# Re-timing the hand-over from the attention phase to the routed expert phase: scatter, attention output, expert bias and table scheduling, scratch placement, an early activation table load and early expert weights

A Trainium2 kernel in raw Bass, reviewed for correctness before it was run.

## The reference

~~~python
import numpy as np
import jax
import jax.numpy as jnp
def _softmax(x, axis=-1):
    return jax.nn.softmax(x, axis=axis)
def _gelu(x):
    return jax.nn.gelu(x, approximate=True)
def _silu(x):
    return jax.nn.silu(x)
def _sigmoid(x):
    return jax.nn.sigmoid(x)
def _layernorm(x, axis=-1, eps=1e-05):
    m = jnp.mean(x, axis=axis, keepdims=True)
    v = jnp.var(x, axis=axis, keepdims=True)
    return (x - m) / jnp.sqrt(v + eps)
def _scatter_add(tgt, idx, src, axis=0):
    return tgt.at[idx].add(src)
def _segment_sum(src, seg, n):
    return jax.ops.segment_sum(src, seg, n)
kernel_name = 'mk_early_fusion_d1_tok_img512_r4_ea23ac'
def setup_inputs(seed: int=0):
    np.random.seed(seed)
    _w = jnp.asarray
    def _rec_inputs():
        import jax
        import jax.numpy as jnp
        _rk = jax.random.key(seed)
        x = -0.000356955 + 1 * jax.random.normal(jax.random.fold_in(_rk, 1), (32, 3, 224, 224), jnp.float32)
        txt = 0.0185972 + 1.43333 * jax.random.normal(jax.random.fold_in(_rk, 2), (32, 77, 128), jnp.float32)
        return (x, txt)
    x, txt = _rec_inputs()
    def _L0_tok_setup():
        import jax, jax.numpy as jnp
        import numpy as np
        key = jax.random.key(seed)
        k1, k2, k3 = jax.random.split(key, 3)
        B, C, H, W = (128, 3, 224, 224)
        E, p = (128, 16)
        K = C * p * p
        img = jax.random.normal(k1, (B, C, H, W), dtype=jnp.float32)
        w = jax.random.normal(k2, (E, K), dtype=jnp.float32) * (1.0 / np.sqrt(K))
        b = jax.random.normal(k3, (E,), dtype=jnp.float32)
        return {'img': img, 'w': w, 'b': b, 'patch_size': p}
    _L0_tok_all = _L0_tok_setup()
    _L0_tok_in = {k: v for k, v in _L0_tok_all.items() if k in ('w', 'b')}
    del _L0_tok_all
    def _L0_attn_setup():
        import jax, jax.numpy as jnp
        import numpy as np
        CHUNK = 64
        THETA = 10000.0
        def rope2d(x):
            b, h, n, d = x.shape
            pad = -n % CHUNK
            if pad:
                x = jnp.pad(x, ((0, 0), (0, 0), (0, pad), (0, 0)))
            c = (n + pad) // CHUNK
            x = x.reshape(b, h, c, CHUNK, d)
            inv = 1.0 / THETA ** (jnp.arange(0, d, 4, dtype=jnp.float32) / d)
            fl = jnp.arange(CHUNK, dtype=jnp.float32)[:, None] * inv[None, :]
            cos_l, sin_l = (jnp.cos(fl), jnp.sin(fl))
            fc = jnp.arange(c, dtype=jnp.float32)[:, None] * inv[None, :]
            cos_c, sin_c = (jnp.cos(fc)[:, None, :], jnp.sin(fc)[:, None, :])
            x1, x2, x3, x4 = jnp.split(x, 4, axis=-1)
            r1 = x1 * cos_l - x2 * sin_l
            r2 = x1 * sin_l + x2 * cos_l
            r3 = x3 * cos_c - x4 * sin_c
            r4 = x3 * sin_c + x4 * cos_c
            out = jnp.concatenate([r1, r2, r3, r4], axis=-1).reshape(b, h, c * CHUNK, d)
            return out[:, :, :n]
        key = jax.random.key(seed)
        ks = jax.random.split(key, 6)
        dim, heads = (128, 8)
        b, n = (2, 512)
        s = 0.02
        return {'x': jax.random.normal(ks[0], (b, n, dim), dtype=jnp.float32), 'w_qkv': jax.random.normal(ks[1], (3 * dim, dim), dtype=jnp.float32) * s, 'b_qkv': jnp.zeros((3 * dim,), dtype=jnp.float32), 'w_pre': jax.random.normal(ks[2], (heads, heads), dtype=jnp.float32) * 0.3, 'w_post': jax.random.normal(ks[3], (heads, heads), dtype=jnp.float32) * 0.3, 'w_out': jax.random.normal(ks[4], (dim, dim), dtype=jnp.float32) * s, 'b_out': jnp.zeros((dim,), dtype=jnp.float32)}
    _L0_attn_all = _L0_attn_setup()
    _L0_attn_in = {k: v for k, v in _L0_attn_all.items() if k in ('w_qkv', 'b_qkv', 'w_pre', 'w_post', 'w_out', 'b_out')}
    del _L0_attn_all
    def _L0_ffn_setup():
        import jax, jax.numpy as jnp
        import numpy as np
        EPS = 1e-05
        TOP_K = 2
        def layer_norm(x, g, b):
            m = x.mean(-1, keepdims=True)
            v = ((x - m) ** 2).mean(-1, keepdims=True)
            return (x - m) / jnp.sqrt(v + EPS) * g + b
        key = jax.random.key(seed)
        ks = jax.random.split(key, 8)
        B, S, D, E, H = (8, 128, 128, 8, 512)
        x = jax.random.normal(ks[0], (B, S, D), dtype=jnp.float32)
        Wg = jax.random.normal(ks[1], (D, E), dtype=jnp.float32) * 0.02
        W1 = jax.random.normal(ks[2], (E, D, H), dtype=jnp.float32) * 0.02
        b1 = jnp.zeros((E, H), dtype=jnp.float32)
        W2 = jax.random.normal(ks[3], (E, H, D), dtype=jnp.float32) * 0.02
        b2 = jnp.zeros((E, D), dtype=jnp.float32)
        ln_g = jnp.ones((D,), dtype=jnp.float32)
        ln_b = jnp.zeros((D,), dtype=jnp.float32)
        out_g = jnp.ones((D,), dtype=jnp.float32)
        out_b = jnp.zeros((D,), dtype=jnp.float32)
        return {'x': x, 'Wg': Wg, 'W1': W1, 'b1': b1, 'W2': W2, 'b2': b2, 'ln_g': ln_g, 'ln_b': ln_b, 'out_g': out_g, 'out_b': out_b}
    _L0_ffn_all = _L0_ffn_setup()
    _L0_ffn_in = {k: v for k, v in _L0_ffn_all.items() if k in ('Wg', 'W1', 'b1', 'W2', 'b2', 'ln_g', 'ln_b', 'out_g', 'out_b')}
    del _L0_ffn_all
    return {'x': x, 'txt': txt, 'L0_tok_w': _L0_tok_in['w'], 'L0_tok_b': _L0_tok_in['b'], 'L0_attn_w_qkv': _L0_attn_in['w_qkv'], 'L0_attn_b_qkv': _L0_attn_in['b_qkv'], 'L0_attn_w_pre': _L0_attn_in['w_pre'], 'L0_attn_w_post': _L0_attn_in['w_post'], 'L0_attn_w_out': _L0_attn_in['w_out'], 'L0_attn_b_out': _L0_attn_in['b_out'], 'L0_ffn_Wg': _L0_ffn_in['Wg'], 'L0_ffn_W1': _L0_ffn_in['W1'], 'L0_ffn_b1': _L0_ffn_in['b1'], 'L0_ffn_W2': _L0_ffn_in['W2'], 'L0_ffn_b2': _L0_ffn_in['b2'], 'L0_ffn_ln_g': _L0_ffn_in['ln_g'], 'L0_ffn_ln_b': _L0_ffn_in['ln_b'], 'L0_ffn_out_g': _L0_ffn_in['out_g'], 'L0_ffn_out_b': _L0_ffn_in['out_b']}
def reference(x, txt, L0_tok_w, L0_tok_b, L0_attn_w_qkv, L0_attn_b_qkv, L0_attn_w_pre, L0_attn_w_post, L0_attn_w_out, L0_attn_b_out, L0_ffn_Wg, L0_ffn_W1, L0_ffn_b1, L0_ffn_W2, L0_ffn_b2, L0_ffn_ln_g, L0_ffn_ln_b, L0_ffn_out_g, L0_ffn_out_b):
    import jax
    import jax.numpy as jnp
    def _L0_tok_ref(img, w, b, patch_size):
        import jax, jax.numpy as jnp
        import numpy as np
        B, C, H, W = img.shape
        p = patch_size
        Hp, Wp = (H // p, W // p)
        S = Hp * Wp
        patches = img.reshape(B, C, Hp, p, Wp, p)
        patches = patches.transpose(0, 2, 4, 1, 3, 5).reshape(B, S, C * p * p)
        out = jnp.einsum('bsk,ek->bse', patches, w) + b
        return out
    def _L0_attn_ref(x, w_qkv, b_qkv, w_pre, w_post, w_out, b_out):
        import jax, jax.numpy as jnp
        import numpy as np
        CHUNK = 64
        THETA = 10000.0
        def rope2d(x):
            b, h, n, d = x.shape
            pad = -n % CHUNK
            if pad:
                x = jnp.pad(x, ((0, 0), (0, 0), (0, pad), (0, 0)))
            c = (n + pad) // CHUNK
            x = x.reshape(b, h, c, CHUNK, d)
            inv = 1.0 / THETA ** (jnp.arange(0, d, 4, dtype=jnp.float32) / d)
            fl = jnp.arange(CHUNK, dtype=jnp.float32)[:, None] * inv[None, :]
            cos_l, sin_l = (jnp.cos(fl), jnp.sin(fl))
            fc = jnp.arange(c, dtype=jnp.float32)[:, None] * inv[None, :]
            cos_c, sin_c = (jnp.cos(fc)[:, None, :], jnp.sin(fc)[:, None, :])
            x1, x2, x3, x4 = jnp.split(x, 4, axis=-1)
            r1 = x1 * cos_l - x2 * sin_l
            r2 = x1 * sin_l + x2 * cos_l
            r3 = x3 * cos_c - x4 * sin_c
            r4 = x3 * sin_c + x4 * cos_c
            out = jnp.concatenate([r1, r2, r3, r4], axis=-1).reshape(b, h, c * CHUNK, d)
            return out[:, :, :n]
        b, n, dim = x.shape
        heads = w_pre.shape[0]
        d = dim // heads
        scale = d ** (-0.5)
        qkv = x @ w_qkv.T + b_qkv
        q, k, v = jnp.split(qkv, 3, axis=-1)
        def to_heads(t):
            return t.reshape(b, n, heads, d).transpose(0, 2, 1, 3)
        q, k, v = (to_heads(q), to_heads(k), to_heads(v))
        q = rope2d(q)
        k = rope2d(k)
        logits = jnp.einsum('bhid,bhjd->bhij', q, k) * scale
        logits = jnp.einsum('bhij,gh->bgij', logits, w_pre)
        attn = jax.nn.softmax(logits, axis=-1)
        attn = jnp.einsum('bhij,gh->bgij', attn, w_post)
        out = jnp.einsum('bhij,bhjd->bhid', attn, v)
        out = out.transpose(0, 2, 1, 3).reshape(b, n, dim)
        return out @ w_out.T + b_out
    def _L0_ffn_ref(x, Wg, W1, b1, W2, b2, ln_g, ln_b, out_g, out_b):
        import jax, jax.numpy as jnp
        import numpy as np
        EPS = 1e-05
        TOP_K = 2
        def layer_norm(x, g, b):
            m = x.mean(-1, keepdims=True)
            v = ((x - m) ** 2).mean(-1, keepdims=True)
            return (x - m) / jnp.sqrt(v + EPS) * g + b
        xn = layer_norm(x, ln_g, ln_b)
        logits = jnp.einsum('bsd,de->bse', xn, Wg)
        probs = jax.nn.softmax(logits, axis=-1)
        top_p, top_i = jax.lax.top_k(probs, TOP_K)
        conf = top_p / top_p.sum(-1, keepdims=True)
        h = jax.nn.gelu(jnp.einsum('bsd,edh->bseh', xn, W1) + b1)
        o = jnp.einsum('bseh,ehd->bsed', h, W2) + b2
        sel = jnp.take_along_axis(o, top_i[..., None], axis=2)
        combined = jnp.einsum('bskd,bsk->bsd', sel, conf)
        return layer_norm(x + combined, out_g, out_b)
    h = _L0_tok_ref(x, L0_tok_w, L0_tok_b, 16)
    h = jnp.concatenate([h, txt], axis=1)
    h = h + _L0_attn_ref(_layernorm(h, axis=-1), L0_attn_w_qkv, L0_attn_b_qkv, L0_attn_w_pre, L0_attn_w_post, L0_attn_w_out, L0_attn_b_out)
    h = h + _L0_ffn_ref(_layernorm(h, axis=-1), L0_ffn_Wg, L0_ffn_W1, L0_ffn_b1, L0_ffn_W2, L0_ffn_b2, L0_ffn_ln_g, L0_ffn_ln_b, L0_ffn_out_g, L0_ffn_out_b)
    return h
_drawn_inputs = setup_inputs
def setup_inputs(seed=0):
    import zlib
    import numpy as np
    out = dict(_drawn_inputs(seed))
    spreads = {'L0_attn_b_qkv': (0.0, 0.57),
     'L0_attn_b_out': (0.0, 0.1),
     'L0_ffn_b1': (0.0, 0.8),
     'L0_ffn_b2': (0.0, 0.282),
     'L0_ffn_ln_g': (1.0, 0.6),
     'L0_ffn_ln_b': (0.0, 0.7),
     'L0_ffn_out_g': (1.0, 0.2),
     'L0_ffn_out_b': (0.0, 0.1)}
    factors = {'L0_attn_w_qkv': 3.04,
     'L0_attn_w_pre': 8.0,
     'L0_attn_w_post': 2.973,
     'L0_ffn_W1': 3.331,
     'L0_ffn_W2': 3.109}
    for name, (base, spread) in spreads.items():
        noise = np.random.default_rng([zlib.crc32(name.encode()), seed]).standard_normal(out[name].shape)
        drawn = base * np.exp(spread * noise) if base else spread * noise
        out[name] = jnp.asarray(drawn.astype(out[name].dtype))
    for name, factor in factors.items():
        out[name] = (out[name] * factor).astype(out[name].dtype)
    return out
~~~

## The kernel before

This version passed the check below.

Parts that the change does not touch are left out, as marked.

~~~python
import numpy as np
import concourse.bass as bass
from concourse import mybir
from contextlib import ExitStack
B, C, IMG, P16 = 32, 3, 224, 16
HP = IMG // P16
TXT, D, NH, DH = 77, 128, 8, 16
NE, FH = 8, 512
NPATCH = HP * HP
N = NPATCH + TXT
R = NPATCH // 2
NT = 3
NV = N + N % 2
NP = NT * R
FULL = N // 128
RT = N - FULL * 128
NR = 2
HR = NH // NR
RM = HR * RT
MQ = FULL * 128
NU = NH + 1
NW = N + N % 2
AC = NU + NR
KP = 128
QP = C * P16 * P16 // KP
FC = FH // 128
EPS = 1e-5
ROW = D + 2 * NE
TT = 256
TH = TT // 128
REGION = B * N + TT
TILES = (2 * B * N + NE * (TT - 1)) // TT
TILES += -TILES % 4
DUMMY = NE * REGION
EB = 4
UP = 4
UE = 8
SMALL = {
# ... lines 39 to 60 left out
def early_fusion_kernel(nc, x, txt, w_tok, w_qkvr, small_in, w1, b2, w2, rope, tail, tiota,
# ... lines 62 to 64 left out
    ALU, ACT, AX = mybir.AluOpType, mybir.ActivationFunctionType, mybir.AxisListType
    ctx = ExitStack()
    with ctx:
        def sb(name, shape, dt=f32):
            return ctx.enter_context(nc.sbuf_tensor(name, shape, dt))
        def sem(name):
            return ctx.enter_context(nc.semaphore(name))
        small = sb("small", list(small_in.shape))
        part, at = {}, 0
        for name, (rows_, shape) in SMALL.items():
# ... lines 75 to 79 left out
            at += size
        (bqk, bv, wpre, wpostc, wpost, wout, bout, btok, wgate, lng, lnb, outg, outb, idn, sumb, b1c, iot, cst, trf, own,
         fold) = (part[name] for name in SMALL)
        wtok = sb("wtok", [KP, QP, D])
# ... lines 84 to 88 left out
        xhi, xlo = (rounded_[:, 4 * FH + 2 * i * TT:4 * FH + 2 * (i + 1) * TT].rearrange("p (u n) -> p u n", u=2)
                    for i in range(2))
        w2s = sb("w2s", [128, NE * FC * D])
        b2hl = sb("b2hl", [128, NE * D], f32r)
        cosT = sb("cosT", [D, 2, NP])
# ... lines 94 to 97 left out
        BW = NE * D // 128
# ... lines 99 to 102 left out
        trb = sb("trb", [R, 2, R], bf16)
        stage = sb("stage", [128, 2, 2048])
        arena = sb("arena", [128, HP * IMG])
        xt = arena[:, 0:2 * QP * NPATCH].rearrange("p (u q n) -> p u q n", u=2, q=QP)
        H0 = sb("H0", [R, NT, D])
        HB = sb("HB", [R, 2, NT, D])
# ... lines 109 to 120 left out
        QR = 4
        qs = sb("qs", [D, QR, MQ])
        qrf = sb("qrf", [D, NH, RT])
        VP = sb("VP", [128, 2, NH, FULL, D])
        VR = sb("VR", [RM, 2, NR, D])
# ... lines 126 to 128 left out
        E = sb("E", [128, EB, 2, NW])
        ER = sb("ER", [RM, 2, NW])
        EK = sb("EK", [128, NR, 2, HR, RT])
        EO = sb("EO", [RM, 2, NR, HR, RT])
        AT = sb("AT", [128, NH, FULL, N])
        ATR = sb("ATR", [RM, NR, N])
# ... lines 135 to 155 left out
        mk = sb("mk", [R, 2, NT, NE])
        cm = sb("cm", [R, 2, NT, NE])
        ms = sb("ms", [R, NT, NE])
        msb = sb("msb", [R, NT, NE], bf16)
        dd = sb("dd", [R, NT, NE])
        tokb = sb("tokb", [R, NT, NE])
        base = sb("base", [R, NE])
        ps_ = sb("pos", [R, NT, NE])
        sl = sb("sl", [R, 2, NT, NE])
        slu = sb("slu", [R, 2, 2, NT], u32)
        cnt = sb("cnt", [1, NE])
        cni = sb("cni", [1, 2, NE], i32)
        ntl = sb("ntl", [1, NE])
        cum = sb("cum", [1, NE])
        adr = sb("adr", [1, 3, NE])
        cmp_, cda = (stage[0:1, i, 0:TILES * NE].rearrange("p (n e) -> p n e", e=NE) for i in range(2))
        tio = sb("tio", [1, 2, TILES])
        tabf = sb("tabf", [1, 4, TILES])
        tab = sb("tab", [1, 2, TILES], u32)
        basu = sb("basu", [1, NE], u32)
        tailt = sb("tailt", [128, ROW])
        XB = arena[:, 0:UP * TH * ROW].rearrange("p (u h c) -> p u h c", u=UP, h=TH)
        b1f = sb("b1f", [128, NE * FC])
        GT = VP[:, 0].rearrange("p (a h) t d -> p a (h t d)", a=2).rearrange("p a (c n) -> p a c n", c=FC)
        cd = sb("cd", [128, UP, TH, 2])
        du = sb("du", [128, UP, TH, 1], u32)
        OT = arena[:, UP * TH * ROW:UP * TH * (ROW + D)].rearrange("p (u h d) -> p u h d", u=UP, h=TH)
        w = NT * D
        def parts(buf, count, size, at=0):
            flat = buf[:, at:at + count * size]
            return [flat[:, i * size:(i + 1) * size].rearrange("p (t d) -> p t d", t=NT) for i in range(count)]
        flat = dict(a=stage[0:R].rearrange("p a n -> p (a n)"), b=AT[0:R].rearrange("p h c n -> p (h c n)"),
                    c=VP[0:R].rearrange("p u h c d -> p (u h c d)"))
        res = parts(flat["a"], UE // 2, 2 * w) + parts(flat["b"], UE // 2, 2 * w)
        RES = [a.rearrange("p t (k d) -> p t k d", k=2) for a in res]
        H3, T3 = parts(w1hi[0:R].bitcast(f32), UE, w), parts(w1lo[0:R].bitcast(f32), UE, w)
        H3b = parts(w1hi[0:R + 1].bitcast(f32), UE, w)
        Y3, fin = parts(w2s[0:R], UE, w), parts(flat["c"], UE, w)
# ... lines 194 to 197 left out
        PS = ctx.enter_context(nc.psum_tensor("PS", [128, 8, 512], f32))
        TB, ACC, MA, MB = 4, 5, 6, 7
        acc = PS[:, ACC, 0:N]
        names = """tok_weights qkv_weights small_weights w1_loaded w2_loaded setup_gpsimd setup_vector vp_rest w1_hi bv_sum bv_cols bv_ps bout_sb
            weights_rounded b1_ps b1_kept b2_zero bias_in bias_hi bias_lo bias_kept bias_loaded x0 x1 txt_loaded kept_h rest av_rest
            tok_ps xnT_ps qk_ps v_ps h0 bn1 bn2 bn3 stats1 stats2 stats3 rstd1 rstd1_steps xn xnT_sb hb rope qk_sb
            q_scaled qr vp scores_ps max exp recip probs probs_act own probsT_ps probsT_sb av_ps attn_sb proj_ps h1
            rstd2 kept_norm rstd2_steps y2 xhat x2T_ps x2T_sb gate_ps gate_sb top8 logit_gap gap_exp choice_steps masks both
            share_steps routed_cols rank_ps pos pos_steps pos_read slots scat0 scat1 table_steps table_ready ends_ready
            tails row0 row1 row2 row3 xT_ps w_sb x_hi x_lo hidden_ps gelu out_ps out_sb cols place out0
            out1 out2 out3 in0 in1 in2 in3 in4 in5 in6 in7 nr3 y3 t3 rstd3 rstd3_steps carried bias_row sum_ps res_ps c3 g3 fin st0 st1 st2 st3 st4 st5 st6 st7"""
        S = {n: sem(n) for n in names.split()}
# ... lines 210 to 216 left out
        def behind(i, u, lag, has):
            if u < lag:
                return (i - 1, u - lag + NU) if has["res"] else None
            return (i, u - lag) if has["attn"] else None
        def ahead_of(i, u, lead, has):
            if u + lead < NU:
                return (i, u + lead) if has["attn"] else None
            return (i + 1, u + lead - NU) if has["emb"] else None
        def steps(eng, step):
            def peeled(i):
                step(i, i % 2, dict(attn=i < B, emb=i < B - 1, res=1 <= i <= B, rout=i >= 2, late=i >= 3,
                                     load=i < B - 2))
            every = dict(attn=True, emb=True, res=True, rout=True, late=True, load=True)
            for i in range(4):
                peeled(i)
# ... lines 232 to 234 left out
            for i in range(B - 2, B + 2):
                peeled(i)
        def slots(eng, total, stages, by_expert=(), ring=UP):
            ahead = [a for a, _ in stages]
            def expert(t):
                return eng.value_load(tab[0:1, 0, bass.ds(t, 1)], min_val=0, max_val=NE - 1)
            def peeled(s):
                for a, stage_ in stages:
# ... lines 243 to 247 left out
            for h in range(2):
                need = {u + a for a, stage_ in stages if stage_ in by_expert for u in (2 * h, 2 * h + 1)}
                if need:
                    first, count = min(need), max(need) - min(need) + 1
                    regs = [eng.alloc_register(f"expert{h}{n}") for n in range(count)]
                    halves.append((first, regs, {first + n: bass.RuntimeValue.of_register_unchecked(
                        r, min_val=0, max_val=NE - 1) for n, r in enumerate(regs)}))
            def load_experts(h, s):
                if halves:
                    first, regs, _ = halves[h]
                    eng.reg_load(regs, tab[0:1, 0, bass.ds(s + first, len(regs))])
            load_experts(0, 2 * ring)
            with eng.Fori(2 * ring, total - 2 * ring + 1, ring) as s:
# ... lines 261 to 271 left out
        def _(sp):
# ... lines 273 to 290 left out
            def step(i, par, has):
                if has["load"]:
                    load(i + 2, par)
                if has["res"]:
                    sp.wait_ge(S["h1"], i)
                    sp.dma_start(h1_dram[i - 1], H1[:].rearrange("p t d -> p (t d)")).then_inc(S["kept_h"], 16)
# ... lines 297 to 317 left out
            slots(sp, TILES, [(0, load_tile)])
            sp.wait_ge(S["w_sb"], TILES)
            for p in range(UE):
                sp.dma_start(H3b[p][R:R + 1], outb[0:1].unsqueeze(1).broadcast_to([1, NT, D])
                             ).then_inc(S["bias_row"], 16)
            for u in range(UP):
                sp.wait_ge(S[f"out{u}"], 16 * TH * (TILES // UP))
            sp.wait_ge(S["kept_h"], 16 * B)
            def load_image(k, p):
# ... lines 327 to 329 left out
                sp.dma_start(res[p][:, 0:2], rows[0:NPATCH, :].rearrange("(t p) w -> p t w", t=2)
                             ).then_inc(S[f"in{p}"], 16)
                sp.dma_start(res[p][0:TXT, 2], rows[NPATCH:N, :]).then_inc(S[f"in{p}"], 16)
                sp.dma_start(H3[p], h1_dram[k].rearrange("p (t d) -> p t d", t=NT)).then_inc(S[f"in{p}"], 16)
            def store(k, p):
# ... lines 335 to 342 left out
        def _(pool):
# ... lines 344 to 448 left out
            def place(j, par):
# ... lines 450 to 460 left out
                carry_wait(par)
                g_.tensor_copy(slu[:, par], sl[:, :, :, 0]).then_inc(S["slots"], 1)
            def scatter(j, par, k):
                if k == 0:
                    pool.wait_ge(S["slots"], j + 1)
                    pool.wait_ge(S["xhat"], j + 1)
                    carry_wait(par)
# ... lines 468 to 470 left out
                        out=routed, out_offset=bass.IndirectOffsetOnAxis(ap=slu[0:rows, par, k, t:t + 1], axis=0),
                        in_=xr[0:rows, par, t, :], in_offset=None).then_inc(S[f"scat{par}"], 16)
            norm1(0)
            rope_add(0, 0, 0)
            rope_add(0, 0, 1)
            pool.wait_ge(S["setup_gpsimd"], 5)
            rest_queries(0, 0)
            hb(0, 0)
            def step(i, par, has):
                for u in range(NU):
                    before = behind(i, u, 1, has)
                    if before and before[1] > 0:
                        rest_keys(*before)
                    if u == 0 and has["late"]:
                        place(i - 3, 1 - par)
                    if u == (0 if has["res"] else 7) and has["late"]:
                        scatter(i - 3, 1 - par, 0)
                    if u == (1 if has["res"] else 7) and has["late"]:
                        scatter(i - 3, 1 - par, 1)
                    if u == 3 and has["emb"]:
                        norm1(i + 1)
                    if u == 5 and has["res"]:
                        norm2(i - 1)
                    if u == 6:
                        if has["emb"]:
                            rope_add(i + 1, 1 - par, 0)
                            rest_queries(i + 1, 1 - par)
                        if has["rout"]:
                            shares(i - 2)
                    if u == 7:
                        if has["emb"]:
                            rope_add(i + 1, 1 - par, 1)
                        if has["rout"]:
                            both_masks(i - 2)
                            routed_columns(i - 2, par)
                    if u == 8 and has["emb"]:
                        hb(i + 1, 1 - par)
            steps(pool, step)
            place(B - 1, 1)
            scatter(B - 1, 1, 0)
            scatter(B - 1, 1, 1)
            def scatter_out(t, u):
                if not below(t, UP):
                    pool.wait_ge(S["carried"], t - UP + 1)
                pool.wait_ge(S["out_sb"], t + 1)
                pool.wait_ge(S["place"], t + 1)
                carry_wait(2 + u).then_inc(S["carried"], 1)
                for h in range(TH):
                    g_.indirect_dma_start(
                        out=results.rearrange("n (k d) -> (n k) d", k=2),
                        out_offset=bass.IndirectOffsetOnAxis(ap=du[:, u, h, :], axis=0), in_=OT[:, u, h, :],
                        in_offset=None, bounds_check=2 * B * N - 1, oob_is_err=False).then_inc(S[f"out{u}"], 16)
            slots(pool, TILES, [(0, scatter_out)])
            def norm3(k, p):
                pool.wait_ge(S["stats3"], k + 1)
# ... lines 526 to 531 left out
                g_.tensor_tensor(nm3[:, p], nm3[:, p], rs3[:, p], ALU.mult).then_inc(S["rstd3"], 1)
            slots(pool, B, [(0, norm3)], ring=UE)
        @block.scalar
        def _(act):
# ... lines 536 to 538 left out
            for a in range(2):
                act.dma_start(stage[:, a, :], w1[:, a * 2048:(a + 1) * 2048]).then_inc(S["w1_loaded"], 16)
            for dst, src in ((w2s, w2), (tio, tiota), (tailt, tail)):
                act.dma_start(dst[:], src).then_inc(S["w2_loaded"], 16)
# ... lines 543 to 569 left out
            def scaled(i, u):
# ... lines 571 to 578 left out
                last.then_inc(S["probs_act"], 1)
            def probsT(i, u):
                act.wait_ge(S["probsT_ps"], turn_no(i, u) + 1)
                if u == 0:
                    if not below(i, 1):
                        act.wait_ge(S["av_ps"], NH * i)
                    nc.scalar.copy(AT[:, :, :, MQ:N].rearrange("p g c q -> p c g q"),
                                   PS[:, TB, 0:FULL * NH * RT].rearrange("p (c g q) -> p c g q", c=FULL, g=NH)
                                   ).then_inc(S["probsT_sb"], 1)
                else:
                    if not below(i, 1):
                        act.wait_ge(S["av_ps"], NH * (i - 1) + u)
                    nc.scalar.copy(AT[:, u - 1, :, 0:MQ], PS[:, TB, :].rearrange("p (c q) -> p c q", c=FULL)
                                   ).then_inc(S["probsT_sb"], 1)
            def restT(i, r):
# ... lines 594 to 596 left out
                nc.scalar.copy(ATR[:, r, :], PS[0:RM, TB, 0:N]).then_inc(S["probsT_sb"], 1)
            def attn_out(i):
                act.wait_ge(S["av_rest"], NR * (i + 1))
                if below(i, 1):
# ... lines 601 to 610 left out
            def x2_T(j):
                act.wait_ge(S["x2T_ps"], j + 1)
                if not below(j, 1):
                    act.wait_ge(S["gate_ps"], j)
                nc.scalar.activation(x2T[:], PS[:, MB, 0:NP], ACT.Identity, bias=lnb[:, 0:1], scale=lng[:, 0:1]
                                     ).then_inc(S["x2T_sb"], 1)
            def normed2(j):
# ... lines 618 to 623 left out
                last.then_inc(S["y2"], 1)
            def xhat(j, par):
                act.wait_ge(S["y2"], j + 1)
                act.wait_ge(S["rstd2_steps"], 6 * j + 6)
                if not below(j, 2):
                    act.wait_ge(S[f"scat{par}"], 48 * (j - par))
                for t in range(NT):
                    last = nc.scalar.activation(xr[:, par, t, 0:D], y2[:, t, :], ACT.Copy, scale=rr2[:, t:t + 1])
                last.then_inc(S["xhat"], 1)
            normedT(0)
            q_hi(0, 0, 0)
            q_hi(0, 0, 1)
            def step(i, par, has):
                for u in range(NU):
                    head = behind(i, u, 3, has)
                    if head:
                        probsT(*head)
                    before = behind(i, u, 1, has)
                    if before:
                        scaled(*before)
                    lead = ahead_of(i, u, 3, has)
                    if lead and lead[1] > 0:
                        q_hi(lead[0], par if u + 3 < NU else 1 - par, lead[1] - 1)
                    if has["attn"]:
                        exps(i, par, u)
                    if head and head[1] in (HR, NH):
                        restT(head[0], head[1] // HR - 1)
                    if u == 0 and has["rout"]:
                        xhat(i - 2, par)
                    if u == 1 and has["rout"]:
                        x2_T(i - 2)
                    if u == 3 and has["res"]:
                        attn_out(i - 1)
                    if u == 5 and has["rout"]:
                        act.wait_ge(S["logit_gap"], i - 1)
                        nc.scalar.activation(ed[:], dl[:], ACT.Exp).then_inc(S["gap_exp"], 1)
                    if u == 5 and has["emb"]:
                        normedT(i + 1)
                    if u == 7 and has["res"]:
                        normed2(i - 1)
            steps(act, step)
            act.wait_ge(S["b1_kept"], 1)
            def rounded(t, u):
                act.wait_ge(S["xT_ps"], t + 1)
                if not below(t, 2):
                    act.wait_ge(S["hidden_ps"], 2 * (t - 1))
                nc.scalar.copy(xhi[:, u % 2], PS[:, u % 2, 0:TT]).then_inc(S["x_hi"], 1)
            def gelu(t, u, e):
                if not below(t, 2):
                    act.wait_ge(S["out_ps"], t - 1)
                for c in range(FC):
                    if c % 2 == 0:
                        act.wait_ge(S["hidden_ps"], 2 * t + c // 2 + 1)
                    at = (c % 2) * TT
                    last = nc.scalar.activation(GT[:, u % 2, c], PS[:, 2 + 2 * (u % 2) + c // 2, at:at + TT],
                                                ACT.Gelu_apprx_tanh, bias=b1f[:, bass.ds(e * FC + c, 1)])
                    if c % 2 == 1:
                        last.then_inc(S["gelu"], 1)
            slots(act, TILES, [(2, rounded), (1, gelu)], (gelu,))
            def normed3(k, p):
                act.wait_ge(S["nr3"], k + 1)
# ... lines 685 to 691 left out
            def scale3(k, p):
# ... lines 693 to 696 left out
                last.then_inc(S["c3"], 1)
            slots(act, B, [(0, normed3), (-1, scale3)], ring=UE)
        @block.vector
        def _(dve):
# ... lines 701 to 811 left out
            def experts(j):
# ... lines 813 to 821 left out
                if not below(j, 1):
                    dve.wait_ge(S["slots"], j)
                v.tensor_tensor(mk[:], eq[:], cst[:, 0:2], ALU.mult).then_inc(S["masks"], 1)
            def places(j):
                dve.wait_ge(S["rank_ps"], j + 1)
                if not below(j, 1):
                    dve.wait_ge(S["slots"], j)
                    dve.wait_ge(S["pos_read"], j)
                v.tensor_tensor(ps_[:], PS[0:R, MB, 0:NT * NE].rearrange("p (t e) -> p t e", t=NT),
# ... lines 831 to 842 left out
            def first_weights(a):
                dve.wait_ge(S["w1_loaded"], 32)
                v.tensor_scalar(w1hi[:, a * 2048:(a + 1) * 2048], stage[:, a, :], lng[:, 0:1], None, ALU.mult
                                ).then_inc(S["w1_hi"], 1)
                dve.wait_ge(S["w1_hi"], a + 1)
                v.scalar_tensor_tensor(w1lo[:, a * 2048:(a + 1) * 2048], stage[:, a, :], lng[:, 0:1],
                                       w1hi[:, a * 2048:(a + 1) * 2048].bitcast(f32), ALU.mult, ALU.subtract
                                       ).then_inc(S["weights_rounded"], 1)
            def step(i, par, has):
                for u in range(NU):
# ... lines 853 to 855 left out
                    if before and before[1] > 0:
                        head_probs(*before)
                    if has["attn"]:
                        head_max(i, par, u)
                    if has["emb"]:
                        if u in (6, 7):
                            rope_mul(i + 1, u - 6)
                    if u == 8 and has["emb"]:
                        values(i + 1, 1 - par, 0)
                    if u == 0 and has["attn"] and has["res"]:
                        values(i, par, 1)
                    if u == 2 and has["attn"]:
                        own_keys(i, par)
                    if u in (3, 5) and below(i, 1):
                        first_weights(u // 4)
                    if has["emb"]:
                        if u == 3:
                            token_stats(i + 1)
                        if u == 4:
                            normed(i + 1)
                    if u == 5 and has["res"]:
                        residual(i - 1, 1 - par)
                    if has["rout"]:
                        if u == 3:
                            logits(i - 2)
                        if u == 4:
                            top(i - 2)
                        if u == 6:
                            experts(i - 2)
                        if u == 8:
                            places(i - 2)
            steps(dve, step)
            dve.wait_ge(S["b1_ps"], 1)
            v.tensor_tensor(b1f[:], PS[:, 0, 0:NE * FC], b1c[:], ALU.add).then_inc(S["b1_kept"], 1)
            ts = S["table_steps"]
            done = [0]
            def then(ins):
                done[0] += 1
                ins.then_inc(ts, 1)
                dve.wait_ge(ts, done[0])
            region = cst[0:1, 2, 0, :]
            dve.wait_ge(S["pos_read"], B)
            dve.wait_ge(S["w2_loaded"], 48)
            v.tensor_copy(basu[:], base[0:1, :]).then_inc(S["ends_ready"], 1)
            then(v.tensor_tensor(cnt[:], base[0:1, :], region, ALU.subtract))
            then(v.tensor_scalar(cni[:, 0], cnt[:], TT - 1.0, None, ALU.add))
            then(v.tensor_scalar(cni[:, 1], cni[:, 0], 8, None, ALU.logical_shift_right))
            then(v.tensor_copy(ntl[:], cni[:, 1]))
            then(v.tensor_copy(cum[:, 0:1], ntl[:, 0:1]))
# ... lines 905 to 909 left out
            then(v.tensor_tensor(adr[:, 0, 0:NE - 1], adr[:, 2, 1:NE], adr[:, 2, 0:NE - 1], ALU.subtract))
            L = NE - 1
            then(v.tensor_tensor(cmp_[:], tio[:, 0].unsqueeze(2).broadcast_to([1, TILES, NE]),
                                 cum[:].unsqueeze(1).broadcast_to([1, TILES, NE]), ALU.is_ge))
            then(v.tensor_tensor(cda[:, :, 0:L], cmp_[:, :, 0:L],
                                 adr[:, 0, 0:L].unsqueeze(1).broadcast_to([1, TILES, L]), ALU.mult))
            then(v.tensor_reduce(tabf[:, 0], cmp_[:, :, 0:L], AX.X, ALU.add))
            then(v.tensor_reduce(tabf[:, 1], cda[:, :, 0:L], AX.X, ALU.add))
            then(v.tensor_tensor(tabf[:, 1], tabf[:, 1], tio[:, 1], ALU.add))
            then(v.tensor_scalar(tabf[:, 2], tabf[:, 1], -1.0, float(DUMMY), ALU.mult, ALU.add))
            then(v.tensor_tensor(tabf[:, 3], tabf[:, 2], cmp_[:, :, L], ALU.mult))
            then(v.tensor_tensor(tabf[:, 1], tabf[:, 1], tabf[:, 3], ALU.add))
            then(v.tensor_copy(tab[:, 0], tabf[:, 0]))
            then(v.tensor_copy(tab[:, 1], tabf[:, 1]))
            v.tensor_copy(hold[0:1, 3:4], tabf[:, 0, 0:1]).then_inc(S["table_ready"], 1)
            def columns(t, u, e):
                dve.wait_ge(S[f"row{u}"], 4 * (t - u) + 16)
                if not below(t, UP):
                    dve.wait_ge(S[f"out{u}"], 16 * TH // UP * (t - u))
                v.tensor_copy(hold[:, 3:4], mhalf[:, 0:1])
                v.tensor_copy(cd[:, u].unsqueeze(3),
                              XB[:, u, :, D:ROW].rearrange("p h (k e) -> p h k e", k=2)[:, :, :, bass.ds(e, 1)]
                              ).then_inc(S["cols"], 1)
                dve.wait_ge(S["cols"], t + 1)
                v.tensor_copy(du[:, u], cd[:, u, :, 1:2]).then_inc(S["place"], 1)
            def weights(t, u, e):
                if not below(t, 2):
                    dve.wait_ge(S["hidden_ps"], 2 * (t - 1))
                v.tensor_copy(W1[:, u % 2], w1hl[:, :, bass.ds(e * FH, FH)]).then_inc(S["w_sb"], 1)
            def split(t, u):
                dve.wait_ge(S["x_hi"], t + 1)
                v.tensor_tensor(xlo[:, u % 2], PS[:, u % 2, 0:TT], xhi[:, u % 2].bitcast(f32), ALU.subtract
                                ).then_inc(S["x_lo"], 1)
            def result(t, u):
                dve.wait_ge(S["out_ps"], t + 1)
                v.tensor_tensor(OT[:, u], PS[:, 6 + u % 2, 0:TH * D].rearrange("p (h d) -> p h d", h=TH),
                                cd[:, u, :, 0:1].broadcast_to([128, TH, D]), ALU.mult).then_inc(S["out_sb"], 1)
            slots(dve, TILES, [(2, split), (2, weights), (1, columns), (0, result)], (weights, columns))
            def stats_back(k, p):
                if below(k, 1):
                    dve.wait_ge(S["kept_norm"], B)
                if not below(k, UE):
                    dve.wait_ge(S["y3"], k - UE + 1)
                v.tensor_copy(nr3[:, p], kept[:, bass.ds(k, 1)].rearrange("p a n t -> p (a n) t")
                              ).then_inc(S["nr3"], 1)
            def sum3(k, p):
                dve.wait_ge(S["sum_ps"], k + 1)
                dve.wait_ge(S["y3"], k + 1)
                v.tensor_tensor(T3[p], PS[0:R, p % 4, 0:w].rearrange("p (t d) -> p t d", t=NT), Y3[p], ALU.add
                                ).then_inc(S["t3"], 1)
            def stats3(k, p):
                dve.wait_ge(S["t3"], k + 1)
                stats(T3[p], mv3[:, p], k, S["bn3"], S["stats3"])
# ... lines 963 to 966 left out
            def output(k, p):
# ... lines 968 to 971 left out
                v.tensor_tensor(fin[p], T3[p], PS[0:R, 4 + p % 4, 0:w].rearrange("p (t d) -> p t d", t=NT), ALU.add
                                ).then_inc(S["fin"], 1)
            slots(dve, B, [(3, stats_back), (-2, scale3), (0, sum3), (-2, output), (0, stats3)], ring=UE)
        @block.tensor
        def _(pe):
# ... lines 977 to 1054 left out
            def weighted(i, par, g):
# ... lines 1056 to 1060 left out
                for c in range(FULL):
                    last = mm(acc, VP[:, par, g, c, :], AT[:, g, c, :], start=(g == 0 and c == 0), stop=False)
                last.then_inc(S["av_ps"], 1)
            def weighted_rest(i, par, r):
# ... lines 1065 to 1067 left out
            def proj(j):
# ... lines 1069 to 1073 left out
                last.then_inc(S["proj_ps"], 1)
            def x2T_(j, par):
                pe.wait_ge(S["xhat"], j + 1)
                if not below(j, 1):
# ... lines 1078 to 1112 left out
            vproj(0)
            pe.wait_ge(S["bv_cols"], 1)
            pe.wait_ge(S["rope"], 4)
            mm(PS[0:R, MB, 0:D], bvs[:, 1:2].broadcast_to([D, R]), wout[:], start=True, stop=True
               ).then_inc(S["bv_ps"], 1)
            def shifted_bias():
                pe.wait_ge(S["exp"], 2 * NU * B)
                pe.wait_ge(S["w1_loaded"], 32)
                w1_ = stage[:].rearrange("p a n -> p (a n)")
                for n in range(NE * FC):
                    last = mm(PS[:, 0, n:n + 1], w1_[:, n * 128:(n + 1) * 128], lnb[:, 0:1], start=True, stop=True)
                last.then_inc(S["b1_ps"], 1)
            def step(i, par, has):
                emb = has["emb"]
                for u in range(NU):
                    if u == 4 and not has["attn"] and has["res"]:
                        shifted_bias()
                    head = behind(i, u, 3, has)
                    hpar = par if u >= 3 else 1 - par
                    last = behind(i, u, 4, has)
                    lpar = par if u >= 4 else 1 - par
                    if u == 3 and last:
                        weighted(last[0], lpar, last[1] - 1)
                        weighted_rest(last[0], lpar, last[1] // HR - 1)
                    if has["attn"]:
                        scores(i, par, u)
                    if head:
                        probs_T(*head)
                    if u == 8 and emb:
                        vproj(i + 1)
                    if u != 3 and last and last[1] > 0:
                        weighted(last[0], lpar, last[1] - 1)
                    if u != 3 and last and last[1] == HR:
                        weighted_rest(last[0], lpar, last[1] // HR - 1)
                    if head and head[1] in (HR, NH):
                        rest_T(head[0], hpar, head[1] // HR - 1)
                    if u == 1 and has["rout"]:
                        x2T_(i - 2, par)
                    if u == 2 and has["rout"]:
                        gate(i - 2)
                    if emb:
                        if u in (1, 2):
                            tok(i + 1, 1 - par, u - 1)
                        if u == 5:
                            xn_T(i + 1)
                        if u in (6, 7):
                            qk(i + 1, u - 6, 0)
                            qk(i + 1, u - 6, 1)
                    if u == 4 and has["res"]:
                        proj(i - 1)
                    if u == 8 and has["rout"]:
                        rank(i - 2, emb)
            steps(pe, step)
            pe.wait_ge(S["table_ready"], 1)
            pe.wait_ge(S["attn_sb"], B)
            pe.wait_ge(S["bias_loaded"], 16)
            pe.wait_ge(S["w2_loaded"], 48)
            pe.wait_ge(S["weights_rounded"], 2)
            def rowsT(t, u):
                pe.wait_ge(S[f"row{u}"], 4 * (t - u) + 16)
                if not below(t, 2):
                    pe.wait_ge(S["x_lo"], t - 1)
                for h in range(TH):
                    last = tr(PS[:, u % 2, h * 128:(h + 1) * 128], XB[:, u, h, 0:D], idn[:])
                last.then_inc(S["xT_ps"], 1)
            def hidden(t, u):
                pe.wait_ge(S["x_lo"], t + 1)
                pe.wait_ge(S["w_sb"], t + 1)
                whi, wlo = W1[:, u % 2, 0], W1[:, u % 2, 1]
                for c in range(FC):
                    if c % 2 == 0 and not below(t, 2):
                        pe.wait_ge(S["gelu"], 2 * (t - 2) + c // 2 + 1)
# ... lines 1185 to 1191 left out
            def second(t, u, e):
# ... lines 1193 to 1195 left out
                for h in range(TH):
                    o = PS[:, 6 + u % 2, h * D:(h + 1) * D]
                    for c in range(FC):
                        mm(o, GT[:, u % 2, c, h * 128:(h + 1) * 128], w2s[:, bass.ds(e * FH + c * D, D)],
                           start=(c == 0), stop=False)
                    last = mm(o, ones2[:], b2hl[:, bass.ds(e * D, D)], start=False, stop=True)
                last.then_inc(S["out_ps"], 1)
            slots(pe, TILES, [(2, rowsT), (1, hidden), (0, second)], (second,))
            def sums(k, p):
                pe.wait_ge(S[f"in{p}"], 6 * (k - p) + 48)
# ... lines 1206 to 1211 left out
            def kept_rows(k, p):
# ... lines 1213 to 1216 left out
                mm(PS[0:R, 4 + p % 4, 0:w].rearrange("p (t d) -> p t d", t=NT), sumb[:], H3b[p], start=True, stop=True
                   ).then_inc(S["res_ps"], 1)
            slots(pe, B, [(0, sums), (-1, kept_rows)], ring=UE)
def kernel(x, txt, L0_tok_w, L0_tok_b, L0_attn_w_qkv, L0_attn_b_qkv, L0_attn_w_pre, L0_attn_w_post, L0_attn_w_out,
           L0_attn_b_out, L0_ffn_Wg, L0_ffn_W1, L0_ffn_b1, L0_ffn_W2, L0_ffn_b2, L0_ffn_ln_g, L0_ffn_ln_b,
# ... lines 1222 to 1250 left out
    tail[:, D + NE:] = 4 * B * N
    tile_no = np.arange(TILES, dtype=f)
    b1 = a(L0_ffn_b1).reshape(NE, FC, 128).transpose(2, 0, 1)
    def rows(vec, count=R):
        return np.repeat(a(vec)[None, :], count, axis=0)
# ... lines 1256 to 1258 left out
    parts = {
# ... lines 1260 to 1267 left out
        "fold": np.tile(np.eye(RT, dtype=f), (HR, 1)),
# ... lines 1269 to 1274 left out
    arrays = {
        "x": patches.transpose(0, 2, 1, 3), "txt": a(txt), "w_tok": wtok, "w_qkvr": wqkv, "small": np.concatenate(small, axis=1),
        "w1": a(L0_ffn_W1).transpose(1, 0, 2).reshape(D, NE * FH),
        "b2": a(L0_ffn_b2).reshape(128, -1),
        "w2": a(L0_ffn_W2).reshape(NE * FC, 128, D).transpose(1, 0, 2).reshape(128, NE * FC * D),
        "rope": rope, "tail": tail, "tiota": np.stack([tile_no, TT * tile_no])[None],
    }
# ... lines 1282 to 1284 left out
    for name, v in arrays.items():
        v = np.ascontiguousarray(v)
        ins[f"in_{name}"] = v
        args.append(nc.dram_tensor(f"in_{name}", v.shape, mybir.dt.from_np(v.dtype), kind="ExternalInput").ap())
    for name, shape in (("routed", (DUMMY + TT, ROW)), ("results", (B * N, 2 * D)), ("h1", (B, R, NT * D))):
        args.append(nc.dram_tensor(f"dram_{name}", shape, f32).ap())
    args.append(nc.dram_tensor("dram_bias", (2, NE * D), mybir.dt.float32r).ap())
    args.append(nc.dram_tensor("out_0", (B, N, D), f32, kind="ExternalOutput").ap())
# ... lines 1293 to 1296 left out
~~~

## The change

The change shortens the stretch between the last attention step and the first expert tile. The tile table no longer waits for the expert-bias matmuls: `shifted_bias` runs after the PE steps, and the vector engine folds the bias in after it has announced the table. The table scratch moves from `stage` to `AT`, because `stage` still holds W1 for those matmuls. The Gelu table is loaded early through a dummy activation, the first two expert weight tiles are copied before the tile loop, and the attention output copy, last scatters and transposes move to slots where their inputs are ready sooner.

~~~diff
--- before.py
+++ after.py
@@ -167,15 +167,17 @@
         cni = sb("cni", [1, 2, NE], i32)
         ntl = sb("ntl", [1, NE])
         cum = sb("cum", [1, NE])
         adr = sb("adr", [1, 3, NE])
-        cmp_, cda = (stage[0:1, i, 0:TILES * NE].rearrange("p (n e) -> p n e", e=NE) for i in range(2))
+        cmp_, cda = (AT[0:1, 2 * i:2 * i + 2].rearrange("p h c n -> p (h c n)")[:, 0:TILES * NE].rearrange(
+            "p (n e) -> p n e", e=NE) for i in range(2))
         tio = sb("tio", [1, 2, TILES])
         tabf = sb("tabf", [1, 4, TILES])
         tab = sb("tab", [1, 2, TILES], u32)
         basu = sb("basu", [1, NE], u32)
         tailt = sb("tailt", [128, ROW])
         XB = arena[:, 0:UP * TH * ROW].rearrange("p (u h c) -> p u h c", u=UP, h=TH)
+        warm = sb("warm", [128, 1])
         b1f = sb("b1f", [128, NE * FC])
         GT = VP[:, 0].rearrange("p (a h) t d -> p a (h t d)", a=2).rearrange("p a (c n) -> p a c n", c=FC)
         cd = sb("cd", [128, UP, TH, 2])
         du = sb("du", [128, UP, TH, 1], u32)
@@ -482,11 +484,11 @@
                     if before and before[1] > 0:
                         rest_keys(*before)
                     if u == 0 and has["late"]:
                         place(i - 3, 1 - par)
-                    if u == (0 if has["res"] else 7) and has["late"]:
+                    if u == 0 and has["late"]:
                         scatter(i - 3, 1 - par, 0)
-                    if u == (1 if has["res"] else 7) and has["late"]:
+                    if u == 1 and has["late"] and has["res"]:
                         scatter(i - 3, 1 - par, 1)
                     if u == 3 and has["emb"]:
                         norm1(i + 1)
                     if u == 5 and has["res"]:
@@ -502,8 +504,10 @@
                             rope_add(i + 1, 1 - par, 1)
                         if has["rout"]:
                             both_masks(i - 2)
                             routed_columns(i - 2, par)
+                    if u == 8 and has["late"] and not has["res"]:
+                        scatter(i - 3, 1 - par, 1)
                     if u == 8 and has["emb"]:
                         hb(i + 1, 1 - par)
             steps(pool, step)
             place(B - 1, 1)
@@ -635,34 +639,37 @@
             q_hi(0, 0, 1)
             def step(i, par, has):
                 for u in range(NU):
                     head = behind(i, u, 3, has)
-                    if head:
+                    if u == 3 and has["res"]:
+                        attn_out(i - 1)
+                    if head and u != 3:
                         probsT(*head)
                     before = behind(i, u, 1, has)
                     if before:
                         scaled(*before)
                     lead = ahead_of(i, u, 3, has)
                     if lead and lead[1] > 0:
                         q_hi(lead[0], par if u + 3 < NU else 1 - par, lead[1] - 1)
+                    if head and u == 3:
+                        probsT(*head)
                     if has["attn"]:
                         exps(i, par, u)
                     if head and head[1] in (HR, NH):
                         restT(head[0], head[1] // HR - 1)
                     if u == 0 and has["rout"]:
                         xhat(i - 2, par)
                     if u == 1 and has["rout"]:
                         x2_T(i - 2)
-                    if u == 3 and has["res"]:
-                        attn_out(i - 1)
                     if u == 5 and has["rout"]:
                         act.wait_ge(S["logit_gap"], i - 1)
                         nc.scalar.activation(ed[:], dl[:], ACT.Exp).then_inc(S["gap_exp"], 1)
                     if u == 5 and has["emb"]:
                         normedT(i + 1)
                     if u == 7 and has["res"]:
                         normed2(i - 1)
             steps(act, step)
+            nc.scalar.activation(warm[:], lng[:, 0:1], ACT.Gelu_apprx_tanh)
             act.wait_ge(S["b1_kept"], 1)
             def rounded(t, u):
                 act.wait_ge(S["xT_ps"], t + 1)
                 if not below(t, 2):
@@ -884,10 +891,8 @@
                             experts(i - 2)
                         if u == 8:
                             places(i - 2)
             steps(dve, step)
-            dve.wait_ge(S["b1_ps"], 1)
-            v.tensor_tensor(b1f[:], PS[:, 0, 0:NE * FC], b1c[:], ALU.add).then_inc(S["b1_kept"], 1)
             ts = S["table_steps"]
             done = [0]
             def then(ins):
                 done[0] += 1
@@ -921,8 +926,10 @@
             then(v.tensor_tensor(tabf[:, 1], tabf[:, 1], tabf[:, 3], ALU.add))
             then(v.tensor_copy(tab[:, 0], tabf[:, 0]))
             then(v.tensor_copy(tab[:, 1], tabf[:, 1]))
             v.tensor_copy(hold[0:1, 3:4], tabf[:, 0, 0:1]).then_inc(S["table_ready"], 1)
+            dve.wait_ge(S["b1_ps"], 1)
+            v.tensor_tensor(b1f[:], PS[:, 0, 0:NE * FC], b1c[:], ALU.add).then_inc(S["b1_kept"], 1)
             def columns(t, u, e):
                 dve.wait_ge(S[f"row{u}"], 4 * (t - u) + 16)
                 if not below(t, UP):
                     dve.wait_ge(S[f"out{u}"], 16 * TH // UP * (t - u))
@@ -935,17 +942,22 @@
             def weights(t, u, e):
                 if not below(t, 2):
                     dve.wait_ge(S["hidden_ps"], 2 * (t - 1))
                 v.tensor_copy(W1[:, u % 2], w1hl[:, :, bass.ds(e * FH, FH)]).then_inc(S["w_sb"], 1)
+            for first in range(2):
+                weights(first, first, dve.value_load(tab[0:1, 0, first:first + 1], min_val=0, max_val=NE - 1))
+            def later_weights(t, u, e):
+                if not below(t, 2):
+                    weights(t, u, e)
             def split(t, u):
                 dve.wait_ge(S["x_hi"], t + 1)
                 v.tensor_tensor(xlo[:, u % 2], PS[:, u % 2, 0:TT], xhi[:, u % 2].bitcast(f32), ALU.subtract
                                 ).then_inc(S["x_lo"], 1)
             def result(t, u):
                 dve.wait_ge(S["out_ps"], t + 1)
                 v.tensor_tensor(OT[:, u], PS[:, 6 + u % 2, 0:TH * D].rearrange("p (h d) -> p h d", h=TH),
                                 cd[:, u, :, 0:1].broadcast_to([128, TH, D]), ALU.mult).then_inc(S["out_sb"], 1)
-            slots(dve, TILES, [(2, split), (2, weights), (1, columns), (0, result)], (weights, columns))
+            slots(dve, TILES, [(2, split), (2, later_weights), (1, columns), (0, result)], (later_weights, columns))
             def stats_back(k, p):
                 if below(k, 1):
                     dve.wait_ge(S["kept_norm"], B)
                 if not below(k, UE):
@@ -1124,10 +1136,8 @@
                 last.then_inc(S["b1_ps"], 1)
             def step(i, par, has):
                 emb = has["emb"]
                 for u in range(NU):
-                    if u == 4 and not has["attn"] and has["res"]:
-                        shifted_bias()
                     head = behind(i, u, 3, has)
                     hpar = par if u >= 3 else 1 - par
                     last = behind(i, u, 4, has)
                     lpar = par if u >= 4 else 1 - par
@@ -1145,10 +1155,8 @@
                     if u != 3 and last and last[1] == HR:
                         weighted_rest(last[0], lpar, last[1] // HR - 1)
                     if head and head[1] in (HR, NH):
                         rest_T(head[0], hpar, head[1] // HR - 1)
-                    if u == 1 and has["rout"]:
-                        x2T_(i - 2, par)
                     if u == 2 and has["rout"]:
                         gate(i - 2)
                     if emb:
                         if u in (1, 2):
@@ -1157,13 +1165,16 @@
                             xn_T(i + 1)
                         if u in (6, 7):
                             qk(i + 1, u - 6, 0)
                             qk(i + 1, u - 6, 1)
+                    if u == 1 and has["rout"]:
+                        x2T_(i - 2, par)
                     if u == 4 and has["res"]:
                         proj(i - 1)
                     if u == 8 and has["rout"]:
                         rank(i - 2, emb)
             steps(pe, step)
+            shifted_bias()
             pe.wait_ge(S["table_ready"], 1)
             pe.wait_ge(S["attn_sb"], B)
             pe.wait_ge(S["bias_loaded"], 16)
             pe.wait_ge(S["w2_loaded"], 48)
~~~

## The check

The check is the build for the chip, then a run in the instruction-level simulator with its race detector on. The run must end, and the outputs must be finite and agree with the reference within bounds. The ways it can end:

A. it passes
B. a data race: two accesses to the same memory (SBUF, PSUM or DRAM) that nothing orders, a PSUM bank conflict among them
C. a semaphore race: a wait that different increments can meet, or an increment or clear that is not ordered with a wait and can change what the wait sees
D. deadlock or hang: instructions wait on each other for ever, whether the build finds the cycle, the simulator stops, or the run times out
E. NaN or inf turns up in an output or on the way
F. wrong values: finite, but they differ from the reference by more than the check allows
G. a read of memory that was never written or still holds another tile's data, or an access out of bounds
H. the build refuses the kernel: no space, an operand or instruction that the hardware rules do not allow, or a check of the builder such as low-precision accumulation
I. the chip stops the program with an error

## The review, before the run

Sizes first. N = 273 and FULL = 2. TILES = (17472 + 2040) // 256 = 76, already a multiple of 4, so the table scratch is 608 floats. Each `AT[0:1, 2*i:2*i+2]` slice holds 2·2·273 = 1092, so the two views fit and do not overlap.

**AT as scratch.** PE reads `AT` last in `weighted(B-1, 7)`. `weighted_rest` follows and raises `av_rest`, on which `attn_out` waits. The chain then runs through `attn_sb`, proj, residual, norm, gate and rank to `dve.wait_ge(S["pos_read"], B)`. The later loads into `AT` come after all tiles. Safe.

**stage.** PE reads it in `shifted_bias`, and DVE no longer writes it there. The SP reloads wait on `out{u}`, which lies behind `out_ps`. Safe.

**Scatter.** Only i = B+1 is late without res. `place(B-2)` runs at u = 0, `xhat(B-2)` was issued in step B, and `routed_columns(B-1)` uses the other parity of `xr`. Each parity still gains 96 per image, matching `48 * (j - par)`. Safe.

**ACT order at u = 3.** `attn_out(i-1)` needs `av_rest`, which PE raises at the start of its u = 3. PE's inputs there are `probsT(i-1, 8)` and `restT(i-1, 1)`, both issued by ACT at u = 2. `probsT(i, 0)` still precedes `exps(i, par, 3)`. There is no cycle.

**x2T_ after tok.** Neither visible chain makes tok depend on the x2T result. The banks inside tok are hidden, but its old position directly behind `x2T_` makes sharing MB unlikely.

**Early weights.** `tab` was written under `then`, so `value_load` reads finished data. PE has finished the attention work by `b1_ps`. `w1hl` was written in step 0, and many waited DVE increments follow it. `w_sb` still totals 76: two early and 74 through `later_weights`, with `below(t, 2)` skipping 0 and 1. No deadlock follows, because neither early copy waits.

**warm.** It is written once and never read; `lng` is loaded and finite. It is four bytes per partition.

**PSUM bank 0.** This deserves the least trust. `shifted_bias` writes `PS[:, 0, n:n + 1]` for 32 columns and raises `b1_ps`. DVE reads them in `v.tensor_tensor(b1f[:], PS[:, 0, 0:NE * FC], ...)`.

Bank 0 is next written by `rowsT(0, 0)`: `tr(PS[:, u % 2, h * 128:(h + 1) * 128], ...)`. That covers columns 0:256, including the 32 being read.

Before the change the read stood ahead of the `table_ready` increment in the DVE stream. `pe.wait_ge(S["table_ready"], 1)` therefore protected it as well as the table. Now the read follows that increment.

PE's remaining waits are `attn_sb`, `bias_loaded`, `w2_loaded`, `weights_rounded` and, in `rowsT(0)`, `row0 >= 16`. No visible one proves the later DVE read is done. The row load is issued by SP; its waits are partly hidden, but it needs the table rather than `b1f`.

`b1_kept` is awaited, in the code shown, only by ACT before `rounded`, which comes after the PE transpose. `if not below(t, 2): pe.wait_ge(S["x_lo"], t - 1)` protects bank 0 only from tile 2. `w_sb` is awaited in `hidden(0)`, after `rowsT(0)` and `rowsT(1)`.

The DMA latency probably puts the read first in time, so values would look right. Time is not an ordering, though: this is an unordered read and write of the same PSUM bytes. The Trainium skill's page "PSUM — Partial Sum Buffer" adds that TensorE writing and VectorE reading one bank and quadrant at once is a collision the hardware does not arbitrate. A `pe.wait_ge(S["b1_kept"], 1)` before `rowsT` would close it.

Chances: A 0.17, B 0.71, C 0.02, D 0.03, E 0.01, F 0.02, G 0.01, H 0.02, I 0.01.

Forecast: B.

## The result

The version failed with a data race.

~~~text
PsumBankConflict: PSUM bank conflict (core 0): PE WRITE(PS) and the earlier DVE READ(PS) both use PSUM bank 0, partitions 0-31, and nothing orders them: the earlier instruction is DVE instruction #2219 and engine PE is only synchronized with DVE instructions through #2218. Two engines may not access one 2048-byte PSUM bank within the same 32-partition quadrant at the same time, reads included and whether or not their bytes overlap (here partitions 0-127 on DVE and 0-127 on PE): the bank is one single-ported RAM per partition and the hardware does not arbitrate. On trn2 the NEFF runs to completion and NRT reports TRAINIUM_NC_ERROR_TYPE_PSUM_COLLISION (NRT_EXEC_COMPLETED_WITH_ERR, code 1004), a colliding read can return corrupted data and a colliding Activation or DVE write is mostly dropped; measured for every pairing of a PE write, an Activation read or write and a DVE read or write in one block, clean across quadrants and across banks. Order the two with a semaphore wait, or put them on different banks. (neuron-cc's scheduler fences such pairs, in a pass concourse does not run; Tile serializes the accesses to each PSUM bank.)
Prior Instruction I-5873 : DVE TensorTensor wait:S[b1_ps]>=1 out=[dt.float32@b1f_set:[[32, 128], [1, 32]]] in=[dt.float32@PS_set:[[4096, 128], [1, 32]], dt.float32@small_set+2177:[[2594, 128], [1, 32]]] op=AluOpType.add  update:S[b1_kept]++1
Current Instruction I-9019 :  PE Matmult wait:S[row0]>=16 out=[dt.float32@PS_set:[[4096, 128], [1, 128]]] in=[dt.float32@small_set+1951:[[2594, 128], [1, 128]], dt.float32@arena_set:[[3136, 128], [1, 128]]] start_tensor_calc=True stop_tensor_calc=True is_transpose=True tile_size=(128, 128) tile_position=(0, 0) 
~~~

## The repair

A later version passed the same check. Against the failing version:

~~~diff
--- before.py
+++ after.py
@@ -1168,18 +1168,19 @@
                             qk(i + 1, u - 6, 1)
                     if u == 1 and has["rout"]:
                         x2T_(i - 2, par)
                     if u == 4 and has["res"]:
                         proj(i - 1)
                     if u == 8 and has["rout"]:
                         rank(i - 2, emb)
             steps(pe, step)
             shifted_bias()
+            pe.wait_ge(S["b1_kept"], 1)
             pe.wait_ge(S["table_ready"], 1)
             pe.wait_ge(S["attn_sb"], B)
             pe.wait_ge(S["bias_loaded"], 16)
             pe.wait_ge(S["w2_loaded"], 48)
             pe.wait_ge(S["weights_rounded"], 2)
             def rowsT(t, u):
                 pe.wait_ge(S[f"row{u}"], 4 * (t - u) + 16)
                 if not below(t, 2):
                     pe.wait_ge(S["x_lo"], t - 1)
~~~

## Why

**What went wrong.** The change moved the vector engine's expert-bias read to the other side of the signal that had been protecting it.

`shifted_bias` on PE writes 32 columns of PSUM bank 0, `PS[:, 0, n:n + 1]`, and raises `b1_ps`. The vector engine reads them with `v.tensor_tensor(b1f[:], PS[:, 0, 0:NE * FC], b1c[:], ALU.add).then_inc(S["b1_kept"], 1)`. PE next writes bank 0 in `rowsT`, through `tr(PS[:, u % 2, h * 128:(h + 1) * 128], ...)`.

Before the change, the add came ahead of the table work in the vector stream, and so ahead of the copy that raises `table_ready`. PE's `pe.wait_ge(S["table_ready"], 1)` therefore covered the add without naming it. After the change, the copy raises `table_ready` first, and then come `dve.wait_ge(S["b1_ps"], 1)` and the add. The wait on PE is unchanged, but it now vouches only for what precedes the add.

**How the message follows.**
- The prior instruction is the add: `wait:S[b1_ps]>=1`, output `b1f_set`, `update:S[b1_kept]++1`. It is DVE instruction #2219.
- PE is "only synchronized with DVE instructions through #2218". That fits the `table_ready` copy, which stands directly before the add.
- The current instruction is a transpose waiting `S[row0]>=16`, writing 128 columns at offset 0 of `PS`. With u = 0, `4 * (t - u) + 16` equals 16 only at t = 0, so this is `rowsT(0, 0)` with h = 0.

The write covers columns 0 to 127 and the read covers 0 to 31, so the bytes overlap. A shared bank would have been enough.

**Why no other wait helps.** `if not below(t, 2): pe.wait_ge(S["x_lo"], t - 1)` starts at tile 2. `w_sb`, whose first increments do follow the add, is awaited on PE, in the code shown, only in `hidden`, after `rowsT(0)`. The scalar engine's `b1_kept` wait guards `rounded`, which itself waits for the transpose. The other semaphores PE waits on there do not come from the add.

**The repair.** The single added line is `pe.wait_ge(S["b1_kept"], 1)`, after `shifted_bias()` and before the expert tiles. The add itself raises `b1_kept`, so once PE passes the wait the read is complete, and every later PE write to bank 0 is ordered after it. This is a real ordering and not merely a silenced check.

It creates no cycle. In code order, PE raises `b1_ps` in `shifted_bias()` before it waits, and the vector engine needs `b1_ps` to run the add that raises `b1_kept`.

**What has nothing to do with it.** The repair touches no other line, and the repaired version passed. The table scratch in `AT`, the moved scatters, `attn_out`, `x2T_`, the `warm` activation and the early `weights` copies are therefore not faults under this check. Moving `shifted_bias` does not by itself remove the old order: with the add still ahead of `table_ready`, PE would still have been held (not run). Moving the add alone would have left the same gap (not run).

**What is not settled.** No run shows whether the two accesses overlap in time. The row load may delay the transpose past the read. The cost of the extra wait on PE is not shown either, nor whether giving the bias another bank would do as well (not run).

## On a chip

Yes, if the two accesses meet in time: the Trainium skill's page "PSUM — Partial Sum Buffer" reports that a matmul racing a vector read in one bank and quadrant raises a collision error (status 1004) and that colliding reads mostly return wrong data, which here could corrupt `b1f`, the bias of the expert tiles. Whether they meet, or the row load keeps them apart, is not shown, since the failure comes from the simulator's ordering check.

## The review in hindsight

The forecast of B was right, and the review named the same pair of instructions as the tool.

The deciding step was to ask what `table_ready` had been protecting besides the table. The review compared the add's place before and after the change: "Now the read follows that increment." It then tested each remaining PE wait ahead of `rowsT(0, 0)` and found none that the add's completion feeds. The two tempting candidates were rejected by their position: PE first awaits `w_sb` in `hidden(0)`, and `b1_kept` is awaited, in the code shown, only by the scalar engine, ahead of `rounded`, which follows the transpose.

It also refused to count DMA latency as an order: "Time is not an ordering, though". The fix it proposed, `pe.wait_ge(S["b1_kept"], 1)` before `rowsT`, is the repair that passed.

The places it called safe agree with the repaired run, which kept all of them and passed. Some waits lay in lines left out; the review said so for the row load and for the banks inside `tok`, but not for the chain from `attn_sb` to `pos_read`, parts of which are also left out.

## What to carry to other kernels

When an instruction moves past a semaphore increment in its own engine's stream, list everything that increment used to cover, since a wait may have guarded a buffer its name does not mention. For a PSUM bank handed from one phase to the next, find the wait on the writing engine that proves the last reader has finished, and check the first trips on their own: reuse guards such as `if not below(t, 2)` skip exactly those. A likely delay, such as a DMA in between, is not an ordering; wait on the semaphore that the reader itself raises.
